# A change to a kernel

A Trainium2 kernel in raw Bass. Each change is traced through the code before it is run; then its result is given, and at the end why.

## The inputs

The reference program's inputs, by name, type and shape:

~~~text
L0_attn_x: float32 [4, 512, 128]
L0_attn_norm1_w: float32 [128]
L0_attn_norm2_w: float32 [128]
L0_attn_in_proj_w: float32 [640, 128]
L0_attn_out_proj_w: float32 [128, 128]
L0_attn_fc_w: float32 [512, 128]
L0_attn_proj_w: float32 [128, 512]
L0_ffn_w_up: float32 [512, 128]
L0_ffn_w_down: float32 [128, 512]
L1_attn_q_heads: float32 [128, 128]
L1_attn_k_heads: float32 [128, 128]
L1_attn_v_heads: float32 [128, 128]
L1_attn_output_proj: float32 [128, 128]
L1_ffn_router_w: float32 [128, 8]
L1_ffn_w1: float32 [8, 128, 512]
L1_ffn_b1: float32 [8, 512]
L1_ffn_w2: float32 [8, 512, 128]
L1_ffn_b2: float32 [8, 128]
L1_ffn_sw1: float32 [128, 512]
L1_ffn_sb1: float32 [512]
L1_ffn_sw2: float32 [512, 128]
L1_ffn_sb2: float32 [128]
L2_attn_W_qkv: float32 [128, 384]
L2_attn_b_qkv: float32 [384]
L2_attn_W_proj: float32 [128, 128]
L2_attn_b_proj: float32 [128]
L2_ffn_Win: float32 [128, 64]
L2_ffn_bin_: float32 [64]
L2_ffn_W1: float32 [64, 16]
L2_ffn_b1: float32 [64, 16]
L2_ffn_W2: float32 [64, 16]
L2_ffn_b2: float32 [64]
L2_ffn_Wout: float32 [64, 128]
L2_ffn_bout: float32 [128]
L3_attn_w_qkv: float32 [128, 384]
L3_attn_w_out: float32 [128, 128]
L3_attn_b_out: float32 [128]
L3_attn_void_q: float32 [1, 16, 1, 8]
L3_attn_void_k: float32 [1, 16, 1, 8]
L3_attn_void_v: float32 [1, 16, 1, 8]
L3_attn_attention_trace: float32 [16, 1, 1]
L3_attn_temperature_factor: float32 [16, 1, 1]
L3_ffn_ln_gamma: float32 [128]
L3_ffn_ln_beta: float32 [128]
L3_ffn_router_w: float32 [8, 128]
L3_ffn_gate_up_w: float32 [8, 512, 128]
L3_ffn_down_w: float32 [8, 128, 256]
~~~

## The kernel

This version passes the check below. Parts that the changes do not touch are left out, as marked.

~~~python
from contextlib import ExitStack
import numpy as np
import concourse.bass as bass
from concourse import mybir
F32 = mybir.dt.float32
BF16 = mybir.dt.bfloat16
U32 = mybir.dt.uint32
I32 = mybir.dt.int32
ALU = mybir.AluOpType
ACT = mybir.ActivationFunctionType
AX = mybir.AxisListType
P = 128
D = 128
B, S = 4, 512
NT = B * S // P
CT = S // P
H, HD = 16, 8
G, R = 4, 4
E = 8
SCAN = 64
CAP = 640
ROW = D + 1
NOWHERE = 4 * B * S
ET = CAP // P
HALF = CAP // 2
SLOTS = E * CAP
ROW3 = D + 2
PARTS3 = 2
TOKENS3 = B * S // PARTS3
TILES = 2 * NT // PARTS3 + E - 1
# ... lines 31 to 41 stand in the diff
GATE_SLOTS = {82: 2, 84: 4, 85: 4, 86: 4, 87: 4, 88: 5, 90: 3, 91: 4, 92: 4, 93: 4, 94: 4, 115: 2, 117: 4, 118: 4, 119: 4, 120: 4, 121: 5, 123: 1, 124: 5}
POS_SLOTS, SHARE_SLOTS, EXP_SLOTS = {90: 0, 123: 1}, {92: 0, 124: 1}, {83: 0, 116: 1}
GROUP1 = [range(0, 8), range(8, 12), range(12, 16)]
INSIDE1_SLOTS = {"tr": 39, "out": 41, "st": 42, "ln": 45, "r.tr": 47, "lg": 49}
GATE1_SLOTS = {82: 4, 84: 4, 85: 4, 86: 4, 87: 5, 89: 4, 90: 4, 91: 4, 115: 2, 117: 4, 118: 4, 119: 4, 120: 5, 122: 4, 123: 4, 124: 4}
EXP1_SLOTS, POS1_SLOTS, GATE1_FROM = {83: 0, 116: 1}, {89: 0, 122: 1}, {0: 0, 115: 1}
FIRST1_SLOTS = {**{93 + j: [j] for j in range(8)}, **{125 + j: [8 + j] for j in range(4)}}
SECOND1_SLOTS = {**{105 + j: [j] for j in range(8)}, 132: [8, 9], 133: [10, 11]}
# ... lines 50 to 60 stand in the diff
BEHIND_TILES = {20: range(0, 3), 21: range(3, 6), 22: range(6, 8)}
RES = float(1.0 / np.sqrt(2.0))
EPS32 = float(np.finfo(np.float32).eps)
NEG = -1.0e30
NCOMBO = 72
NLIN = 9
# ... lines 67 to 69 left out
WHOLE = B
# ... lines 71 to 77 left out
NORM_V = "{0}.bn {0}.mv {0}.ln"
# ... lines 79 to 82 left out
VECTOR_STEPS = words(" ".join([
# ... lines 84 to 88 left out
    "o3.tot o3.bn o3.mv r3.lg o3.ln",
    "e.first e.tot", NORM_V.format("e")]))
SCALAR_STEPS = words(" ".join([
    "m.sq m.xT m.k m.a m.g m.v m.qq m.lnq m.rq m.sq2 m.xT2", numbered("m.h", 4), "t.xT", numbered("t.h", 4), "t.hh",
    "p1.xT p1.q p1.k o1.xT r1.xT", numbered("sh.h", 4), EXPERTS_A, "p2.xT p2.q p2.k",
    "o2.xT ch.xT", numbered("ch.h", NJ), "p3.xT p3.q p3.k o3.xT r3.ln r3.xT r3.row"]))
# ... lines 95 to 102 left out
CHOICES = ("{0}max {0}sub {0}sum {0}rcp {0}prob {0}amax {0}aeq {0}arank {0}abest {0}apick {0}not {0}rest {0}bmax {0}beq {0}brank {0}bbest {0}bpick "
           "{0}one {0}two {0}k1 {0}at1 {0}p2 {0}s2 {0}own1 {0}slot1 {0}to1 {0}k2 {0}at2 {0}own2 {0}slot2 {0}to2")
GATES = " ".join(["{0}max {0}sub {0}sum {0}eps {0}rcp {0}prob {0}clip", PICK.format("{0}a"), "{0}m1 {0}rest", PICK.format("{0}b"),
                  "{0}both {0}m2 {0}s0 {0}s1 {0}at{1} {0}o0 {0}o1 {0}d0 {0}d1 {0}to"])
TILE_STEPS = "{0}n {0}le {0}to {0}ge {0}e {0}expert {0}w {0}own {0}skip {0}at {0}row"
# ... lines 108 to 113 left out
SCALAR_WHOLE = words("q0.exp q1.exp x2 q2.exp vk.t vk.w g0.exp g1.exp g2.exp")
# ... lines 115 to 117 left out
LAYER0_SCALAR = words("sq xT k a g v q hm sq2 xT2 h0 h1 h2 h3 t.xT t.h0 t.h1 t.h2 t.h3 p.xT p.q p.k")
LAYER0_VECTOR = words("ss xn decay memory y x1 ss2 xn2 tot ln t.xn ssp t.tot t.ln split values")
# ... lines 120 to 126 left out
COMBINE_VECTOR, COMBINE_VECTOR_TURNS = words("tot ln split values"), "010313021201RR3RRRRRRRR32RRR2R"
COMBINE_GPSIMD, COMBINE_GPSIMD_TURNS = words("rs"), "R0RR132RRRRRRR"
LAYER2_TENSOR, LAYER2_TENSOR_TURNS = words("o.tr o.out c.tr c.s c.out p.tr p.qk p.v p.vs"), "13103202110302312020101310021RR2R3RRRR2R3RRR3R32RR"
LAYER2_SCALAR, LAYER2_SCALAR_TURNS = words("o.xT c.xT h0 h1 h2 h3 h4 h5 h6 h7 p.xT p.q p.k"), "1302111111101301020030000232222222333330310011222333"
LAYER2_VECTOR, LAYER2_VECTOR_TURNS = words("o.tot o.ln c.tot c.ln split values scores"), "1310203211002021310103RRRRRR2R2RRR3R323RRR"
# ... lines 132 to 135 left out
    def __init__(self, sem, engine, chunk_steps, whole_steps, last_only=()):
# ... lines 137 to 140 left out
    def did(self, c, name):
        assert self.order[c][self.count[c]] == name, (c, name, self.order[c][self.count[c]])
        self.count[c] += 1
        return self.sems[c], 1
# ... lines 145 to 147 left out
    at, ramp = [0] * B, -LEAD
# ... lines 149 to 157 left out
def build_program(nc, args, out):
    ctx = ExitStack()
    with ctx:
# ... lines 161 to 164 left out
        V = Steps(sem, "vector", VECTOR_STEPS, VECTOR_WHOLE, words("x1.y0 x1.y1 x1.y2"))
# ... lines 166 to 168 left out
        vec, act, pool, pe, sp = nc.vector, nc.scalar, nc.gpsimd, nc.tensor, nc.sync
# ... lines 170 to 172 left out
        VPAD = sb("VPAD", [P, UNITS * CT * R * 32])
        W0 = sb("W0", [P, 3584])
        PS = ctx.enter_context(nc.psum_tensor("PS", [P, 8, 512], F32))
        def view(base, at, shape, dt=F32, parts=P):
# ... lines 177 to 184 left out
        def bank(i):
            return PS[:, i, :]
# ... lines 187 to 219 left out
        OQ = [view(arena, slot_at[s], [R, S], BF16) for s in range(NB)]
        OK = [view(arena, slot_at[s] + 1024, [R, S], BF16) for s in range(NB)]
# ... lines 222 to 224 left out
        MQ = [view(arena, max_at[s], [S], BF16) for s in range(NB)]
        MK = [view(arena, max_at[s] + 256, [S], BF16) for s in range(NB)]
        PB = view(arena, lanes[2].big, [2, R, S])
        VP = view(VPAD, 0, [UNITS, CT, R * 32]).rearrange("p u j (r d) -> p u j r d", r=R)
        W1E = view(VPAD, 0, [E, 512])
        W2E = view(VPAD, 4096, [E, 4, D])
        WE3 = view(VPAD, 0, [E * 768])
        x3 = [view(arena, lanes[3].big + 1024 + ROW3 * i, [ROW3]) for i in range(NTILE)]
        xT3 = [view(arena, lanes[0].tiles + ROW3 * NTILE + P * i, [P]) for i in range(4)]
        gate3, h3 = ([view(arena, lanes[1].tiles + n + 256 * i, [256]) for i in range(4)] for n in (0, 1024))
        hT3 = [view(arena, lanes[2].tiles + 256 * i, [256]) for i in range(4)]
        y3 = [view(arena, lanes[3].big + 2304 + D * i, [D]) for i in range(NBACK)]
# ... lines 237 to 248 left out
        cst["ident"], cst["headmean"] = sb("c_ident", [P, P])[:], sb("c_headmean", [P, P])[:]
        bf = {n: sb("b_" + n, [P, P], BF16) for n in ("ident",) + masks}
        ident = cst["ident"]
# ... lines 252 to 276 left out
        rw3, lng = sb("rw3", [P, E]), sb("lng", [P, 2])
# ... lines 278 to 281 left out
        counts, expert, begin = sb("counts", [P, E, 16]), sb("expert", [P, TILES]), sb("begin", [P, TILES])
        ahead, own3 = sb("ahead", [P, TILES, E]), sb("own3", [P, TILES, E])
        expert_at, row_at = sb("expert_at", [P, PARTS3 * TILES], I32), sb("row_at", [P, PARTS3 * TILES], I32)
# ... lines 285 to 301 left out
        tile_in, returned3 = [sem(f"tile_in{i}") for i in range(NTILE)], [sem(f"returned3_{i}") for i in range(NBACK)]
        turned3, multiplied3, back_turned3, summed3 = (sem(n) for n in ("turned3", "multiplied3", "back_turned3", "summed3"))
        copied3, gated3, stored3, silu3, hidden3, named3 = (
            sem(n) for n in ("copied3", "gated3", "stored3", "silu3", "hidden3", "named3"))
# ... lines 306 to 395 left out
        def sync_program():
# ... lines 397 to 556 left out
            def rows_behind(part, experts):
                sp.wait_ge(*V.at(WHOLE, f"t{part}.tail"))
                for e in experts:
                    at = nc.values_load(tail_at[0:1, part * E + e:part * E + e + 1], engines=[mybir.EngineType.SP], min_val=0, max_val=SLOTS3 - P,
                                        skip_runtime_bounds_check_because="a count is at most the tokens of the part")
                    load(zeroed3[part], slots3[bass.ds(at, P)], zeros[:])
            rows_behind(0, range(E))
            for t in range(ALL3):
# ... lines 565 to 576 left out
                at = nc.values_load(row_at[0:1, t:t + 1], engines=[mybir.EngineType.SP], min_val=0, max_val=SLOTS3 - P,
                                    skip_runtime_bounds_check_because="the row is clamped to the last tile of the table")
# ... lines 579 to 587 left out
        def tensor_program():
# ... lines 589 to 592 left out
            def product(c, b, w, x, name):
                pe.matmul(bank(b), w, x, start=True, stop=True).then_inc(*T.did(c, name))
            def token_major(c, b, lhs, rhs, nf, name):
                for j in range(CT):
                    for f in range(nf):
                        mm = pe.matmul(PS[:, b, j * D:(j + 1) * D], lhs(f, j), rhs(f), start=(f == 0), stop=(f == nf - 1))
                mm.then_inc(*T.did(c, name))
# ... lines 600 to 622 left out
            def layer0(slot):
                pe.wait_ge(ident_in, 16)
                for step, c in taken(LAYER0_TENSOR, LAYER0_TENSOR_TURNS):
# ... lines 626 to 673 left out
                    elif step == "pr":
                        pe.wait_ge(*A.at(c, "m.h3"))
# ... lines 676 to 689 left out
                    elif step == "dn":
                        pe.wait_ge(*A.at(c, "t.h3"))
                        token_major(c, L.A, lambda f, j: L.hT[:, f, j * P:(j + 1) * P], lambda f: w_dn[:, f, :], 4, "t.dn")
                    elif step == "sum":
                        pe.wait_ge(*PO.at(c, "t.s1"))
                        for j in range(CT):
                            mm = pe.matmul(PS[:, L.B, j:j + 1], L.hsq[:, 0, j * P:(j + 1) * P], ones[:, 0:1], start=True, stop=True)
                        mm.then_inc(*T.did(c, "t.sum"))
# ... lines 698 to 705 left out
            def attention(a):
# ... lines 707 to 721 left out
                def maxima(job):
# ... lines 723 to 729 left out
                    for i in range(2):
                        rows = slice(32 * (2 * rp + i), 32 * (2 * rp + i) + 32)
                        mm = pe.matmul(PS[:, b + i, 0:nk], MQ[s][rows, qt * P:(qt + 1) * P], MK[s][rows, 0:nk], start=True, stop=True)
                    if o["qk"]:
                        for i in range(2):
                            mm = pe.matmul(PS[:, b + i, qt * P:(qt + 1) * P], bf["ident"][:], bf[o["qk"]][:],
                                           start=False, stop=True, skip_group_check=True)
                    mm.then_inc(ring_filled, 1)
# ... lines 738 to 742 left out
                def scores(job):
# ... lines 744 to 754 left out
                    for i in range(2):
                        r, b = 2 * rp + i, score_bank(score_use[a, job] + i)
                        mm = pe.matmul(PS[:, b, q0:S], OK[s][:, r, kt * P:(kt + 1) * P], OQ[s][:, r, q0:S],
                                       start=True, stop=True)
                        if o["kq"]:
                            mm = pe.matmul(PS[:, b, kt * P:(kt + 1) * P], bf["ident"][:], bf[o["kq"]][:],
                                           start=False, stop=True, skip_group_check=True)
                        mm.then_inc(scored, 1)
                def values(block):
# ... lines 764 to 770 left out
                    for r in range(R):
                        mm = pe.matmul(PS[32 * r:32 * r + 32, 7, q0:S], VP[:, u, kt, r, :], PB[:, kt % 2, r, q0:S],
                                       start=(kt == 0), stop=True, skip_group_check=True)
                    mm.then_inc(valued, 1)
                def output(u):
                    b = ring_banks("output", u)
                    pe.wait_ge(evacuated, a * UNITS + u + 1)
                    for j in range(CT):
                        mm = pe.transpose(PS[:, b, j * P:(j + 1) * P], oT[:, j * P:(j + 1) * P], ident)
                    mm.then_inc(ring_filled, 1)
# ... lines 781 to 797 left out
            def inside1(t):
# ... lines 799 to 805 left out
                elif step == "r.tr":
                    pe.wait_ge(*V.at(c, "o1.ln"))
# ... lines 808 to 818 left out
            def places1(g):
                tiles, n = GROUP1[g], len(GROUP1[g])
                first, second, count = places_of(g)
                for pos, M in ((first, M1b), (second, M2b)):
                    mm = pe.matmul(pos, bf["tri"][:], M[:, tiles.start:tiles.stop], start=True, stop=True)
                    for j in range(tiles.stop - 1):
                        i = max(j - tiles.start + 1, 0)
                        mm = pe.matmul(pos[:, i:n], onesb[:], M[:, j:j + 1].broadcast_to([P, n - i, E]), start=False, stop=True, skip_group_check=True)
                for j in range(tiles.stop):
                    mm = pe.matmul(count, onesb[:], M1b[:, j], start=(j == 0), stop=(j == tiles.stop - 1))
                return mm
            def inside3(t):
# ... lines 831 to 837 left out
                elif step == "r.tr":
                    pe.wait_ge(*A.at(c, "r3.ln"))
# ... lines 840 to 852 left out
            def turn3(b, src):
                for j in range(CT):
                    mm = pe.transpose(PS[:, b, j * P:(j + 1) * P], src[:, j, :], ident)
                return mm
            def out3(c, b, w):
                for j in range(CT):
                    mm = pe.matmul(PS[:, b, j * D:(j + 1) * D], lanes[c].xT[:, j * P:(j + 1) * P], w, start=True, stop=True)
                return mm
            def logits3(c, b, w):
                for j in range(CT):
                    mm = pe.matmul(PS[:, b, j * E:(j + 1) * E], lanes[c].xT[:, j * P:(j + 1) * P], w[:], start=True, stop=True)
                return mm
            def after_attention1():
                pe.wait_ge(shared_in, 32)
                pe.wait_ge(*ring_freed[ring_use[0, "output", UNITS - 1]])
                for name in words(AFTER1_TENSOR):
# ... lines 869 to 874 left out
                    elif step == "r.tr":
                        pe.wait_ge(*V.at(c, "o1.ln"))
# ... lines 877 to 894 left out
                    else:
                        pe.wait_ge(*A.at(c, "sh.h3"))
# ... lines 897 to 928 left out
            def expert1_tile(e, j):
# ... lines 930 to 934 left out
                for f in range(4):
                    mm = pe.matmul(expert1_out(e, j), lanes[k].eh[:, f, j * P:(j + 1) * P], W2E[:, e, f, :], start=(f == 0), stop=(f == 3))
                if j == 4:
                    mm.then_inc(*T.did(k, f"x{r}.o4"))
                elif j == 3:
                    mm.then_inc(*T.did(k, f"x{r}.o"))
                elif e == E - 1:
                    mm.then_inc(*T.did(k, f"x{r}.o{j}"))
            def void_weights():
                pe.wait_ge(l3w_in, 16 * 2)
                pe.transpose(PS[:, 6, 0:D], w3qkv[:, 0:D], ident).then_inc(*T.did(WHOLE, "vk.t"))
# ... lines 946 to 948 left out
            def void_scores(c):
                L = lanes[c]
                pe.wait_ge(*A.at(c, "p3.k"))
                for j in range(CT):
                    mm = pe.matmul(PS[:, L.A, j * H:(j + 1) * H], L.xT[:, j * P:(j + 1) * P], vkw[:], start=True, stop=True)
                mm.then_inc(*T.did(c, "p3.vs"))
            def combine_and_prep(slot):
# ... lines 956 to 960 left out
                for step, c in taken(COMBINE_TENSOR, COMBINE_TENSOR_TURNS):
# ... lines 962 to 964 left out
                    if step == "tr":
                        turned_input(c, "p2", "cb.ln")
# ... lines 967 to 973 left out
            def layer2(slot):
                for step, c in taken(LAYER2_TENSOR, LAYER2_TENSOR_TURNS):
# ... lines 976 to 985 left out
                    elif step == "c.tr":
                        pe.wait_ge(*V.at(c, "o2.ln"))
# ... lines 988 to 994 left out
                    elif step == "p.tr":
                        turned_input(c, "p3", "ch.ln")
# ... lines 997 to 1002 left out
            def places3(g):
                tiles, first = GROUP3[g], GROUP_PART[g] * NT // 2
                n = len(tiles)
                pos = PS[:, counts_bank(g), 0:n * E + E].rearrange("p (j e) -> p j e", e=E)
                mm = pe.matmul(pos[:, 0:n], bf["tri"][:], M1b[:, tiles.start:tiles.stop], start=True, stop=True)
                for j in range(first, tiles.stop - 1):
                    i = max(j - tiles.start + 1, 0)
                    mm = pe.matmul(pos[:, i:n], onesb[:], M1b[:, j:j + 1].broadcast_to([P, n - i, E]),
                                   start=False, stop=True, skip_group_check=True)
                for j in range(first, tiles.stop if g != 1 else first):
                    mm = pe.matmul(pos[:, n], onesb[:], M1b[:, j], start=(j == first), stop=(j == tiles.stop - 1))
                return mm
            def last_chunk3(step):
# ... lines 1016 to 1021 left out
                elif step == "r.tr":
                    pe.wait_ge(*A.at(c, "r3.ln"))
                    turn3(b, lanes[c].rows[:, 0, :, 0:D]).then_inc(*T.did(c, "r3.tr"))
                elif step == "lg":
                    pe.wait_ge(*A.at(c, "r3.xT"))
                    logits3(c, b, rw3).then_inc(*T.did(c, "r3.lg"))
                elif step == "pos2":
# ... lines 1029 to 1072 stand in the diff
            attend = [attention(a) for a in range(3)]
            layer0(attend[0])
            for t in rest(LAYER0_TENSOR_TURNS):
                attend[0](t)
            after_attention1()
            experts1()
# ... lines 1079 to 1086 left out
        def scalar_program():
            def evacuate(c, tag, b, dst, name=None):
                act.wait_ge(*T.at(c, tag))
                act.copy(dst, bank(b)).then_inc(*A.did(c, name))
            def activated(c, tag, b, dst, func, name, **kw):
                act.wait_ge(*T.at(c, tag))
                act.activation(dst, bank(b), func, **kw).then_inc(*A.did(c, name))
            def blank_rows(a, c):
                act.wait_ge(*PO.at(WHOLE, "zeros"))
                act.wait_ge(*(T.at(c, "t.sum"), V.at(c, "cb.tot"), T.at(c, "ch.out"))[a])
                act.copy(view(arena, lanes[c].big, [2 * R * S]), zeros[:, 0:1].broadcast_to([P, 2 * R * S])).then_inc(blanked[c], 1)
            def operand(c, tag, n, scale, bias):
# ... lines 1099 to 1101 left out
                act.activation(L.parts[:, n, 0, :], bank(b), ACT.Identity, scale=scale, bias=bias)
                act.activation(L.pair[:, n, :], bank(b), ACT.Identity, scale=scale, bias=bias).then_inc(*A.did(c, f"{tag}.{part}"))
            def layer0():
                act.dma_start(w_in, args["L0_attn_in_proj_w"]).then_inc(win_in, 16)
                act.dma_start(n1[:], args["L0_attn_norm1_w"]).then_inc(win_in, 16)
                act.dma_start(ident, args["c_ident"]).then_inc(ident_in, 16)
                act.wait_ge(*PO.at(WHOLE, "eps"))
                for step, c in taken(LAYER0_SCALAR, LAYER0_SCALAR_TURNS):
                    L = lanes[c]
                    M = L.tmp
# ... lines 1112 to 1135 left out
                    elif step in ("h0", "h1", "h2", "h3"):
# ... lines 1137 to 1140 left out
                    elif step in ("t.h0", "t.h1", "t.h2", "t.h3"):
                        n = int(step[3])
                        activated(c, f"t.u{n}", (L.A, L.B)[n % 2], L.hT[:, n, :], ACT.Gelu, f"t.h{n}")
                        if n == 3:
                            act.wait_ge(*A.at(c, "t.h3"))
# ... lines 1146 to 1154 left out
            def attention(a):
# ... lines 1156 to 1172 left out
                def evacuation(u):
# ... lines 1174 to 1176 left out
                    act.copy(oT, bank(7)).then_inc(evacuated, 1)
# ... lines 1178 to 1188 left out
            def inside1(t):
                step, c = inside(0, t)
                if step in ("tr", "r.tr"):
                    use = ring_use[0, step, c]
                    act.wait_ge(ring_filled, use + 1)
                    act.copy(lanes[c].xT, bank(2 * (use % 2))).then_inc(*A.did(c, "o1.xT" if step == "tr" else "r1.xT"))
                if t in EXP1_SLOTS:
                    exponential1(EXP1_SLOTS[t])
            def exponential1(g):
                act.wait_ge(*V.at(WHOLE, f"q{g}.sub"))
                group = LG[:, GROUP1[g].start:GROUP1[g].stop]
                act.activation(group, group, ACT.Exp).then_inc(*A.did(WHOLE, f"q{g}.exp"))
            def inside3(t):
                step, c = inside(2, t)
                if step in ("tr", "r.tr"):
                    use = ring_use[2, step, c]
                    act.wait_ge(ring_filled, use + 1)
                    if step == "tr":
                        act.copy(lanes[c].xT, bank(2 * (use % 2))).then_inc(*A.did(c, "o3.xT"))
                    else:
                        act.activation(lanes[c].xT, bank(2 * (use % 2)), ACT.Identity, scale=lng[:, 0:1], bias=lng[:, 1:2]).then_inc(*A.did(c, "r3.xT"))
                elif step == "r.ln":
                    row3(c)
                elif step == "row":
                    act.copy(lanes[c].rows[:, 1, :, 0:D], lanes[c].rows[:, 0, :, 0:D]).then_inc(*A.did(c, "r3.row"))
                if t in EXP_SLOTS:
                    exponential3(EXP_SLOTS[t])
            def row3(c):
# ... lines 1217 to 1221 left out
                t.then_inc(*A.did(c, "r3.ln"))
            def after_attention1():
                act.wait_ge(moe_in, 16 * 4)
                for name in words(AFTER1_SCALAR):
# ... lines 1226 to 1233 left out
                    elif step == "row":
                        act.wait_ge(*V.at(c, "o1.ln"))
                        for j in range(CT):
                            t = act.copy(X2[j][:, 0:D], L.X[:, j, :])
# ... lines 1238 to 1259 left out
            def expert1_turned(e):
# ... lines 1261 to 1263 left out
                act.copy(L.exT[:, 0:512], bank(L.A)).then_inc(*A.did(k, f"x{r}.xT"))
                act.copy(L.exT[:, 512:CAP], PS[:, L.B, 0:CAP - 512]).then_inc(*A.did(k, f"x{r}.xT4"))
# ... lines 1266 to 1272 left out
            def void_weights():
                act.wait_ge(*T.at(WHOLE, "vk.t"))
                act.copy(turned_wq[:], PS[:, 6, 0:D]).then_inc(*A.did(WHOLE, "vk.t"))
                act.wait_ge(*T.at(WHOLE, "vk.w"))
                act.copy(vkw[:], PS[:, 6, D:D + H]).then_inc(*A.did(WHOLE, "vk.w"))
# ... lines 1278 to 1310 left out
            def exponential3(g):
                act.wait_ge(*V.at(WHOLE, f"g{g}.sub"))
                group = LG[:, GROUP3[g].start:GROUP3[g].stop]
                act.activation(group, group, ACT.Exp).then_inc(*A.did(WHOLE, f"g{g}.exp"))
            def last_chunk3(step):
# ... lines 1316 to 1318 left out
                elif step == "r.xT":
                    activated(c, "r3.tr", L.A, L.xT, ACT.Identity, "r3.xT", scale=lng[:, 0:1], bias=lng[:, 1:2])
                elif step == "row":
                    act.copy(L.rows[:, 1, :, 0:D], L.rows[:, 0, :, 0:D]).then_inc(*A.did(c, "r3.row"))
                elif step == "r.ln":
                    row3(c)
# ... lines 1325 to 1345 stand in the diff
            experts1()
            combine_and_prep()
            attention(1)
            layer2()
            attention(2)
            experts3()
        def vector_program():
# ... lines 1353 to 1356 left out
            def statistics(c, src, tag):
# ... lines 1358 to 1365 left out
            def normalised(c, src, dst, tag):
# ... lines 1367 to 1370 left out
                t.then_inc(*V.did(c, tag + ".ln"))
# ... lines 1372 to 1379 left out
            def head_values(c, tag, bias=None):
                L = lanes[c]
                vec.wait_ge(*T.at(c, tag + ".v"))
                for j in range(CT):
                    o = VP[:, c * G:(c + 1) * G, j, :, 0:HD]
                    i = chunk_of(L.B)[:, j, :].rearrange("p (g r d) -> p g r d", g=G, r=R)
                    if bias is None:
# ... lines 1387 to 1404 left out
            def layer0(slot):
                vec.wait_ge(*PO.at(WHOLE, "heads"))
                for step, c in taken(LAYER0_VECTOR, LAYER0_VECTOR_TURNS):
# ... lines 1408 to 1411 left out
                    M = L.tmp
                    first = M["heads"].rearrange("p (c s) -> p c s", s=SCAN)[:, :, 0:1]
# ... lines 1414 to 1421 left out
                    elif step == "decay":
# ... lines 1423 to 1425 left out
                        vec.tensor_scalar(M["clamped"], M["a"], 0.6, 0.9995, ALU.max, ALU.min).then_inc(*V.did(c, "m.cl"))
                        vec.wait_ge(*V.at(c, "m.cl"))
                        vec.tensor_copy(M["cut"], M["clamped"]).then_inc(*V.did(c, "m.cut"))
                        vec.tensor_copy(first, M["clamped"].rearrange("p (c s) -> p c s", s=SCAN)[:, :, 0:1]).then_inc(*V.did(c, "m.heads"))
# ... lines 1430 to 1435 left out
                    elif step == "memory":
# ... lines 1437 to 1441 left out
                        vec.tensor_tensor_scan(M["cut"], M["clamped"], M["u"], 0.0, ALU.mult, ALU.add).then_inc(*V.did(c, "m.mem"))
                    elif step == "y":
                        vec.wait_ge(*A.at(c, "m.rq"))
                        vec.tensor_tensor(M["q"], bank(L.B), M["q"], ALU.mult).then_inc(*V.did(c, "m.qn"))
# ... lines 1446 to 1471 left out
                    elif step == "t.xn":
                        vec.wait_ge(*PO.at(c, "t.rs"))
                        vec.wait_ge(*V.at(c, "m.ln"))
# ... lines 1475 to 1613 left out
            def choices1(g):
                tag, n, own = f"q{g}.", len(GROUP1[g]), slice(GROUP1[g].start, GROUP1[g].stop)
                lg, m1, m2, other, m = LG[:, own], M1[:, own], M2[:, own], G2[:, 0:n], mk[:, 0:n]
                over_all = m.unsqueeze(2).broadcast_to([P, n, E])
                if g == 0:
                    vec.wait_ge(const_in, 16 * 3)
                    vec.tensor_scalar(slot_row[:, 0], rank[:], -float(CAP), float(CAP * E - 2 * SLOTS), ALU.mult, ALU.add).then_inc(*V.did(WHOLE, "row1"))
# ... lines 1621 to 1631 left out
                vec.wait_ge(*A.at(WHOLE, tag + "exp"))
# ... lines 1633 to 1649 left out
                vec.tensor_copy(M1b[:, own], m1).then_inc(*V.did(WHOLE, tag + "one"))
                yield
                vec.tensor_copy(M2b[:, own], m2).then_inc(*V.did(WHOLE, tag + "two"))
# ... lines 1653 to 1657 left out
                first, second, count = places_of(g)
                p2, k2 = P2[:, own], K2[:, 0:n]
                vec.scalar_tensor_tensor(m1, first, float(CAP), m1, ALU.is_lt, ALU.mult).then_inc(*V.did(WHOLE, tag + "k1"))
                yield
                vec.tensor_tensor(other, first, slot_row[:, 0].unsqueeze(1).broadcast_to([P, n, E]), ALU.add).then_inc(*V.did(WHOLE, tag + "at1"))
# ... lines 1663 to 1675 left out
                vec.tensor_scalar(scatter_to[:, 0, own], slot[:, 0:n], 2.0 * SLOTS, None, ALU.add).then_inc(*V.did(WHOLE, tag + "to1"))
                yield
                vec.scalar_tensor_tensor(k2, k2, float(CAP), m2, ALU.is_lt, ALU.mult).then_inc(*V.did(WHOLE, tag + "k2"))
# ... lines 1679 to 1688 left out
                vec.tensor_scalar(scatter_to[:, 1, own], kept[:, 0:n], 2.0 * SLOTS, None, ALU.add).then_inc(*V.did(WHOLE, tag + "to2"))
# ... lines 1690 to 1705 left out
            def shares1():
                vec.wait_ge(*V.at(WHOLE, "total"))
                vec.scalar_tensor_tensor(M2[:], P2[:], float(CAP), M2[:], ALU.is_lt, ALU.mult).then_inc(*V.did(WHOLE, "mask2"))
# ... lines 1709 to 1846 left out
            def gates3(g):
# ... lines 1848 to 1858 left out
                vec.wait_ge(*A.at(WHOLE, tag + "exp"))
# ... lines 1860 to 1882 left out
                vec.tensor_tensor(M1b[:, j0:j0 + n], m1, m2, ALU.add).then_inc(*V.did(WHOLE, tag + "both"))
# ... lines 1884 to 1899 left out
                vec.tensor_tensor(rest2, pos, base3[:, part].unsqueeze(1).broadcast_to([P, n, E]), ALU.add).then_inc(*V.did(WHOLE, tag + "at"))
# ... lines 1901 to 1918 left out
                vec.tensor_copy(to3[:, :, j0:j0 + n], place3[:, :, j0:j0 + n]).then_inc(*V.did(WHOLE, tag + "to"))
                yield
            def tiles3(part):
                tag, own = f"t{part}.", slice(part * TILES, (part + 1) * TILES)
                every = [P, TILES, E]
# ... lines 1924 to 1930 left out
                vec.tensor_reduce(passed[:], ahead[:, 0:E], AX.X, ALU.add).then_inc(*V.did(WHOLE, tag + "to"))
                yield
                vec.wait_ge(*V.at(WHOLE, tag + "to"))
                vec.tensor_tensor(ahead[:], tile3[:, 0].unsqueeze(2).broadcast_to(every), passed[:].unsqueeze(1).broadcast_to(every), ALU.is_ge
                                  ).then_inc(*V.did(WHOLE, tag + "ge"))
                yield
                vec.wait_ge(*V.at(WHOLE, tag + "ge"))
# ... lines 1938 to 1944 stand in the diff
                vec.wait_ge(*V.at(WHOLE, tag + "w"))
                vec.tensor_tensor(own3[:], ahead[:], weigh[:].unsqueeze(1).broadcast_to(every), ALU.mult).then_inc(*V.did(WHOLE, tag + "own"))
                yield
                vec.wait_ge(*V.at(WHOLE, tag + "own"))
                vec.tensor_reduce(begin[:], own3[:], AX.X, ALU.add).then_inc(*V.did(WHOLE, tag + "skip"))
                yield
                vec.wait_ge(*V.at(WHOLE, tag + "skip"))
                vec.tensor_tensor(begin[:], begin[:], tile3[:, 1 + part], ALU.add).then_inc(*V.did(WHOLE, tag + "at"))
                yield
                vec.wait_ge(*V.at(WHOLE, tag + "at"))
                vec.tensor_scalar(row_at[:, own], begin[:], float(SLOTS3 - P), None, ALU.min).then_inc(*V.did(WHOLE, tag + "row"))
# ... lines 1956 to 1961 left out
            def last_chunk3(step):
                c, L = 3, lanes[3]
                if step == "tot":
# ... lines 1965 to 1967 left out
                    statistics(c, L.tot, "o3")
# ... lines 1969 to 1971 left out
            def end_step(c, step):
                L = lanes[c]
                if step == "first":
                    vec.wait_ge(found3[c], 32)
                    vec.scalar_tensor_tensor(L.tot, L.X, 2.0, L.found[:, 0], ALU.mult, ALU.add).then_inc(*V.did(c, "e.first"))
                elif step == "tot":
                    vec.wait_ge(*V.at(c, "e.first"))
                    vec.tensor_tensor(L.tot, L.tot, L.found[:, 1], ALU.add).then_inc(*V.did(c, "e.tot"))
                elif step == "statistics":
                    vec.wait_ge(*V.at(c, "e.tot"))
                    statistics(c, L.tot, "e")
# ... lines 1983 to 2008 stand in the diff
                    for n in range(steps):
                        next(gates[g])
                    if beat in TAIL_NORMS:
                        c = TAIL_NORMS[beat]
                        normalised(c, lanes[c].tot, lanes[c].X, "o3")
                    if beat in END_BEATS:
                        end_step(*END_BEATS[beat])
                assert [next(g, None) for g in gates] == [None] * len(GROUP3)
                left = range(2, B)
                for c in left:
                    for step in ("first", "tot", "statistics"):
                        end_step(c, step)
                    if c > left.start:
                        end_step(c - 1, "normalised")
                end_step(B - 1, "normalised")
# ... lines 2024 to 2041 left out
        def gpsimd_program():
# ... lines 2043 to 2148 left out
            def second_ids1(g):
                own = slice(GROUP1[g].start, GROUP1[g].stop)
                pool.wait_ge(scattered[g], 16 * len(GROUP1[g]))
                pool.tensor_copy(X[:, own, D], token_rows[:, 1, own]).then_inc(*PO.did(WHOLE, f"ids1_{g}"))
            def second1(j, row):
# ... lines 2154 to 2157 left out
                pool.indirect_dma_start(slots_x, bass.IndirectOffsetOnAxis(ap=scatter_to[:, 1, j:j + 1], axis=0),
                                        row, None, bounds_check=SLOTS - 1, oob_is_err=False).then_inc(scattered[g], 16)
# ... lines 2160 to 2169 left out
            def after_attention1():
                norm(3, "o1")
                pool.wait_ge(*V.at(3, "o1.ln"))
# ... lines 2173 to 2180 left out
            def experts1():
                for r in range(2):
                    for k in range(B):
                        pool.wait_ge(expert_x[k], 16 * (r + 1))
                        pool.tensor_scalar(lanes[k].back[:, r], lanes[k].ex[:, :, D], 1.0, float(NOWHERE), ALU.mult, ALU.add
                                           ).then_inc(*PO.did(k, f"x{r}.id"))
                    for k in range(B):
                        pool.wait_ge(*PO.at(k, f"x{r}.id"))
                        for j in range(ET):
                            pool.wait_ge(*V.at(k, f"x{r}.y4" if (r, k) < (1, B - 1) else ("x1.y0", "x1.y1", "x1.y2", "x1.y", "x1.y4")[j]))
                            pool.indirect_dma_start(rows_y, bass.IndirectOffsetOnAxis(ap=lanes[k].back[:, r, j:j + 1], axis=0),
# ... lines 2192 to 2198 left out
            def layer2(slot):
# ... lines 2200 to 2202 left out
                for step, c in taken(LAYER2_GPSIMD, LAYER2_GPSIMD_TURNS):
# ... lines 2204 to 2208 left out
                    elif step == "c.xb":
                        pool.wait_ge(*V.at(c, "o2.ln"))
# ... lines 2211 to 2230 left out
            def scatter3(i):
                j, n = i // 2, i % 2
                c, g = j // CT, [j in tiles for tiles in GROUP3].index(True)
                if i % (2 * CT) == 0:
                    pool.wait_ge(*PO.at(c, "r3.sh"))
                    pool.wait_ge(*A.at(c, "r3.row"))
                    pool.wait_ge(*V.at(WHOLE, f"g{g}.to"))
                pool.indirect_dma_start(slots3, bass.IndirectOffsetOnAxis(ap=to3[:, n, j:j + 1], axis=0), lanes[c].rows[:, n, j % CT, :], None,
                                        bounds_check=SLOTS3 - 1, oob_is_err=False).then_inc(scattered3[g], 16)
            def inside3(t):
                step, c = inside(2, t)
                if t in BIAS_SLOTS:
                    pool.wait_ge(*V.at(BIAS_SLOTS[t], "p3.low"))
                    biased(BIAS_SLOTS[t], "o3", b3o)
                if step == "st":
                    roots3(c)
                if t in SHARE_SLOTS:
                    shares3(SHARE_SLOTS[t])
# ... lines 2249 to 2260 stand in the diff
                    norm(END_TILES[t], "e")
                pool.wait_ge(named3, t + 1)
                pool.wait_ge(stored3, t + 1)
# ... lines 2264 to 2285 stand in the diff
            def attention(a):
                o = ATT[a]
                def max_rows(u):
                    k = a * UNITS + u
                    if o["void"]:
                        pool.wait_ge(void_low, u + 1)
# ... lines 2292 to 2321 left out
                def slot(t):
                    job = max_job(t)
                    if job is not None and job % 8 == 7:
                        max_rows(job // 8)
                    if turned_unit(t) is not None:
                        row_of_maxima(turned_unit(t))
                    if o["void"] and exp_job(t) is not None and t % 8 == 4:
# ... lines 2329 to 2353 left out
def layout(x):
# ... lines 2355 to 2422 left out
    for s in range(3):
        own, behind = pos // P == s, pos // P > s
# ... lines 2425 to 2430 left out
    for s in range(4):
        own, behind = pos // P == s, pos // P > s
# ... lines 2433 to 2450 left out
~~~

## The check

Each version is built for the chip and then run in the instruction-level simulator with its race detector on. The run must end, and the outputs must be finite and agree with the reference within bounds. A version can fail by a data race, a semaphore race, a deadlock, NaN or inf, wrong values, a read of memory that it has not written, or a refusal by the build. The simulator fills memory that was never written with NaN and refuses most reads of bytes that still belong to an earlier tile.

## Change 1, to the kernel above

~~~diff
--- before.py
+++ after.py
@@ -31,11 +31,11 @@
 PLACES3 = TOKENS3 + P
 SLOTS3 = PARTS3 * E * PLACES3 + P
 ALL3 = PARTS3 * TILES
-END_BEATS = {39: (0, "first"), 40: (0, "tot"), 41: (0, "statistics"), 43: (0, "normalised"),
-             44: (1, "first"), 45: (1, "tot"), 46: (1, "statistics"), 48: (1, "normalised")}
+END_BEATS = {40: (0, "first"), 41: (0, "tot"), 42: (0, "statistics"), 44: (0, "normalised"),
+             45: (1, "first"), 46: (1, "tot"), 47: (1, "statistics"), 49: (1, "normalised")}
 END_TILES = {39: 0, 44: 1}
 NTILE, NBACK = 8, 16
-AHEAD3 = 4
+WIDE3 = 6 * D
 INSIDE = 3
 INSIDE_SLOTS = {"tr": 39, "out": 41, "st": 42, "r.ln": 45, "r.tr": 47, "lg": 49, "row": 50}
 BIAS_SLOTS = {20: 0, 52: 1, 84: 2, 116: 3}
@@ -50,11 +50,11 @@
 IDS1_SLOTS = {104: 0, 131: 1}
 AFTER1_TENSOR = "3.tr 0.f01 3.out 1.f01 0.f2 0.f3 2.f01 3.r.tr 1.f2 1.f3 0.sum 3.lg 2.f2 2.f3 1.sum 3.pos 2.sum 3.f01 3.f2 3.f3 3.sum"
 AFTER1_SCALAR = "3.xT 0.h0 0.h1 1.h0 1.h1 0.h2 0.h3 2.h0 2.h1 3.r.xT 3.row 1.h2 1.h3 2.h2 3.exp 2.h3 3.h0 3.h1 3.h2 3.h3"
-TAIL_TENSOR = {0: "tr", 1: "out", 4: "r.tr", 5: "lg", 9: "pos2"}
-TAIL_SCALAR = {0: "xT", 3: "r.ln", 4: "r.xT", 6: "exp", 8: "row"}
-TAIL_VECTOR = {1: "tot", 5: "lg"}
-TAIL_NORMS = {14: 3, 15: 0, 17: 1, 19: 2}
-TAIL_GATES = {5: (2, 2), 6: (2, 6), 7: (2, 6), 8: (2, 6), 9: (2, 3), 10: (2, 8), 11: (2, 5), 12: (2, 6)}
+TAIL_TENSOR = {0: "tr", 1: "out", 5: "r.tr", 6: "lg", 10: "pos2"}
+TAIL_SCALAR = {0: "xT", 5: "r.ln", 6: "r.xT", 8: "exp", 10: "row"}
+TAIL_VECTOR = {1: "tot", 6: "lg"}
+TAIL_NORMS = {15: 3, 16: 0, 18: 1, 20: 2}
+TAIL_GATES = {6: (2, 2), 7: (2, 6), 8: (2, 6), 9: (2, 6), 10: (2, 3), 11: (2, 8), 12: (2, 5), 13: (2, 6)}
 TAIL_SCATTERS = {8: 2}
 GROUP3 = [range(0, 8), range(8, 12), range(12, 16)]
 GROUP_PART = [0, 1, 1]
@@ -1029,44 +1029,46 @@
                     pe.wait_ge(*V.at(WHOLE, "g2.both"))
                     places3(2).then_inc(*T.did(WHOLE, "g2.pos"))
             def experts3():
-                def expert_of(t):
+                def weights_of(t):
                     if t % TILES == 0:
                         pe.wait_ge(*V.at(WHOLE, f"t{t // TILES}.row"))
-                    return nc.values_load(expert_at[0:1, t:t + 1], engines=[mybir.EngineType.PE], min_val=0, max_val=E - 1,
-                                          skip_runtime_bounds_check_because="the expert is clamped to the last one")
+                    at = nc.values_load(expert_at[0:1, t:t + 1], engines=[mybir.EngineType.PE], min_val=0, max_val=(E - 1) * WIDE3,
+                                        skip_runtime_bounds_check_because="the expert is clamped to the last one")
+                    return WE3[:, bass.ds(at, WIDE3)]
                 pe.wait_ge(ffn3_in, 16 * 2 * E)
                 pe.wait_ge(*ring_freed[-1])
-                experts = {0: expert_of(0)}
-                for beat in range(ALL3 + 3):
-                    if 1 <= beat <= ALL3:
-                        t = beat - 1
+                weights = {}
+                for beat in range(ALL3 + 4):
+                    if 2 <= beat < ALL3 + 2:
+                        t = beat - 2
                         if t >= 3:
                             pe.wait_ge(hidden3, t - 2)
                         pe.wait_ge(copied3, t + 1)
-                        pe.matmul(bank(2 * (t % 3) + 1), xT3[t % 4], WE3[:, bass.ds(experts[t] * 768, 512)], start=True, stop=True
-                                  ).then_inc(multiplied3, 1)
+                        pe.matmul(bank(2 * (t % 3) + 1), xT3[t % 4], weights[t][:, 0:4 * P], start=True, stop=True).then_inc(multiplied3, 1)
                     if beat < ALL3:
                         t = beat
-                        if t >= 3:
-                            pe.wait_ge(gated3, t - 2)
                         pe.wait_ge(tile_in[t % NTILE], 16 * (t // NTILE + 1))
-                        pe.transpose(PS[:, 2 * (t % 3), 0:P], x3[t % NTILE][:, 0:D], ident).then_inc(turned3, 1)
-                        if t + 1 < ALL3:
-                            experts[t + 1] = expert_of(t + 1)
-                    if beat >= 3:
-                        t = beat - 3
+                        if t >= 2:
+                            pe.wait_ge(copied3, t - 1)
+                        pe.transpose(PS[:, 2 * (t % 2), 0:P], x3[t % NTILE][:, 0:D], ident).then_inc(turned3, 1)
+                    if 1 <= beat <= ALL3:
+                        weights[beat - 1] = weights_of(beat - 1)
+                    if beat >= 4:
+                        t = beat - 4
                         if t >= 1:
                             pe.wait_ge(stored3, t)
                         pe.wait_ge(gated3, t + 1)
                         for f in range(2):
-                            mm = pe.matmul(PS[:, 7, t % 4 * D:t % 4 * D + D], hT3[t % 4][:, f * P:(f + 1) * P],
-                                           WE3[:, bass.ds(experts[t] * 768 + 512 + f * D, D)], start=(f == 0), stop=(f == 1))
+                            mm = pe.matmul(PS[:, 7, 0:D], hT3[t % 4][:, f * P:(f + 1) * P],
+                                           weights[t][:, 4 * P + f * D:4 * P + (f + 1) * D], start=(f == 0), stop=(f == 1))
                         mm.then_inc(summed3, 1)
-                    if 2 <= beat < ALL3 + 2:
-                        t = beat - 2
+                    if 3 <= beat < ALL3 + 3:
+                        t = beat - 3
+                        if t >= 1:
+                            pe.wait_ge(gated3, t)
                         pe.wait_ge(hidden3, t + 1)
                         for f in range(2):
-                            mm = pe.transpose(PS[:, 2 * (t % 3), P + f * P:2 * P + f * P], h3[t % 4][:, f * P:(f + 1) * P], ident)
+                            mm = pe.transpose(PS[:, 4, f * P:(f + 1) * P], h3[t % 4][:, f * P:(f + 1) * P], ident)
                         mm.then_inc(back_turned3, 1)
                     if beat in TAIL_TENSOR:
                         last_chunk3(TAIL_TENSOR[beat])
@@ -1325,21 +1327,21 @@
                 else:
                     exponential3(2)
             def experts3():
-                for beat in range(ALL3 + 1):
+                for beat in range(ALL3 + 3):
                     if beat in TAIL_SCALAR:
                         last_chunk3(TAIL_SCALAR[beat])
-                    if beat < ALL3:
-                        t = beat
+                    if 2 <= beat < ALL3 + 2:
+                        t = beat - 2
                         if t >= 4:
                             act.wait_ge(hidden3, t - 3)
                         act.wait_ge(multiplied3, t + 1)
                         act.activation(gate3[t % 4], PS[:, 2 * (t % 3) + 1, 0:256], ACT.Silu, scale=x3[t % NTILE][:, D:D + 1]).then_inc(silu3, 1)
-                    if beat >= 1:
-                        t = beat - 1
+                    if beat >= 3:
+                        t = beat - 3
                         if t >= 4:
                             act.wait_ge(summed3, t - 3)
                         act.wait_ge(back_turned3, t + 1)
-                        act.copy(hT3[t % 4], PS[:, 2 * (t % 3), P:3 * P]).then_inc(gated3, 1)
+                        act.copy(hT3[t % 4], PS[:, 4, 0:2 * P]).then_inc(gated3, 1)
             layer0()
             attention(0)
             after_attention1()
@@ -1938,7 +1940,7 @@
                 vec.tensor_reduce(expert[:], ahead[:], AX.X, ALU.add).then_inc(*V.did(WHOLE, tag + "e"))
                 yield
                 vec.wait_ge(*V.at(WHOLE, tag + "e"))
-                vec.tensor_scalar(expert_at[:, own], expert[:], float(E - 1), None, ALU.min).then_inc(*V.did(WHOLE, tag + "expert"))
+                vec.tensor_scalar(expert_at[:, own], expert[:], float(E - 1), float(WIDE3), ALU.min, ALU.mult).then_inc(*V.did(WHOLE, tag + "expert"))
                 yield
                 vec.scalar_tensor_tensor(weigh[:], need[:], -float(P), base3[:, PARTS3 + part], ALU.mult, ALU.add).then_inc(*V.did(WHOLE, tag + "w"))
                 yield
@@ -1983,26 +1985,30 @@
                 else:
                     normalised(c, L.tot, L.X, "e")
             def experts3():
-                for beat in range(ALL3 + 3):
+                for beat in range(ALL3 + 4):
                     if beat < ALL3:
                         t = beat
+                        i = t % NBACK
                         if t >= 4:
                             vec.wait_ge(multiplied3, t - 3)
                         vec.wait_ge(turned3, t + 1)
-                        vec.tensor_scalar(xT3[t % 4], PS[:, 2 * (t % 3), 0:P], lng[:, 0:1], lng[:, 1:2], ALU.mult, ALU.add).then_inc(copied3, 1)
-                    if 1 <= beat <= ALL3:
-                        t = beat - 1
+                        vec.tensor_scalar(xT3[t % 4], PS[:, 2 * (t % 2), 0:P], lng[:, 0:1], lng[:, 1:2], ALU.mult, ALU.add).then_inc(copied3, 1)
+                        if t >= NBACK:
+                            vec.wait_ge(returned3[i], 16 * (t // NBACK))
+                        vec.wait_ge(tile_in[t % NTILE], 16 * (t // NTILE + 1))
+                        vec.tensor_scalar(name3[:, i:i + 1], x3[t % NTILE][:, D + 1:D + 2], 1.0, float(NOWHERE), ALU.mult, ALU.add).then_inc(named3, 1)
+                    if 2 <= beat < ALL3 + 2:
+                        t = beat - 2
                         if t >= 4:
                             vec.wait_ge(back_turned3, t - 3)
                         vec.wait_ge(silu3, t + 1)
-                        vec.scalar_tensor_tensor(h3[t % 4], PS[:, 2 * (t % 3) + 1, 256:512], x3[t % NTILE][:, D:D + 1], gate3[t % 4], ALU.mult, ALU.mult
-                                                 ).then_inc(hidden3, 1)
-                    if beat >= 3:
-                        t = beat - 3
+                        vec.scalar_tensor_tensor(h3[t % 4], PS[:, 2 * (t % 3) + 1, 256:512], x3[t % NTILE][:, D:D + 1], gate3[t % 4], ALU.mult, ALU.mult).then_inc(hidden3, 1)
+                    if beat >= 4:
+                        t = beat - 4
                         if t >= NBACK:
                             vec.wait_ge(returned3[t % NBACK], 16 * (t // NBACK))
                         vec.wait_ge(summed3, t + 1)
-                        vec.tensor_copy(y3[t % NBACK], PS[:, 7, t % 4 * D:t % 4 * D + D]).then_inc(stored3, 1)
+                        vec.tensor_copy(y3[t % NBACK], PS[:, 7, 0:D]).then_inc(stored3, 1)
                     if beat in TAIL_VECTOR:
                         last_chunk3(TAIL_VECTOR[beat])
                     g, steps = TAIL_GATES.get(beat, (0, 0))
@@ -2249,12 +2255,6 @@
                 for at, g in SHARE_SLOTS.items():
                     if 0 <= t - at - 1 < 2 * len(GROUP3[g]):
                         scatter3(2 * GROUP3[g].start + t - at - 1)
-            def name_of(t):
-                i = t % NBACK
-                if t >= NBACK:
-                    pool.wait_ge(returned3[i], 16 * (t // NBACK))
-                pool.wait_ge(tile_in[t % NTILE], 16 * (t // NTILE + 1))
-                pool.tensor_scalar(name3[:, i:i + 1], x3[t % NTILE][:, D + 1:D + 2], 1.0, float(NOWHERE), ALU.mult, ALU.add).then_inc(named3, 1)
             def row_back(t):
                 i = t % NBACK
                 if t in END_TILES:
@@ -2264,22 +2264,13 @@
                 pool.indirect_dma_start(rows_y, bass.IndirectOffsetOnAxis(ap=name3[:, i:i + 1], axis=0), y3[i], None,
                                         bounds_check=2 * B * S - 1, oob_is_err=False).then_inc(returned3[i], 16)
             def experts3():
-                for t in range(AHEAD3):
-                    name_of(t)
                 roots3(3)
-                named = AHEAD3
                 for t in range(ALL3):
                     if t in TAIL_SCATTERS:
                         g = TAIL_SCATTERS[t]
                         shares3(g)
                         for i in range(2 * GROUP3[g].start, 2 * GROUP3[g].stop):
                             scatter3(i)
-                            if i % 2 and named < TILES:
-                                name_of(named)
-                                named += 1
-                    if named < (TILES if t < max(TAIL_SCATTERS) else ALL3) and named - t < NBACK - 1:
-                        name_of(named)
-                        named += 1
                     row_back(t)
                 for c in range(2, B):
                     norm(c, "e")
~~~

### Trace

1. Hunks in order.
- Constants: `END_BEATS` moves one beat later, `AHEAD3` goes, `WIDE3 = 6 * D` = 768 comes.
- `TAIL_*`: tensor entries from "r.tr" on, vector "lg", gates and norms move +1. Scalar "r.ln", "r.xT", "exp", "row" move +2. `TAIL_SCATTERS` stays.
- Tensor `experts3`: 50 beats; stages at t = beat (transpose), beat-1 (register), beat-2 (first product), beat-3 (back-transpose), beat-4 (second product). Banks 0/2, 1/3/5, 4, 7.
- Scalar `experts3`: silu at beat-2, copy of bank 4 into `hT3` at beat-3.
- `tiles3`: `expert_at` holds min(expert, 7) * 768.
- Vector `experts3`: copy and name at beat, hidden at beat-2, store at beat-4; it now writes `name3` and increments `named3`.
- GpSimd: `name_of` and all its calls go; `row_back` keeps `wait_ge(named3, t + 1)` and `wait_ge(stored3, t + 1)`.

2. Sizes: TILES = 2*16/2 + 7 = 23, ALL3 = 46. Vector beats are 0..49, so `END_BEATS` 49 still runs. On the tensor queue the last stages are product t=45 at beat 47, back-transpose at 48 and second product at 49. Scalar's loop runs 0..48: silu 45 at 47, copy 45 at 48. Every stage reaches t=45.

3. Banks 0/2. The transpose of t writes `PS[:, 2 * (t % 2), 0:P]`. Its last reader is Vector's copy of t-2. `pe.wait_ge(copied3, t - 1)` is t-1 copies, covering tile t-2. For t=2 it asks 1; for t=45 it asks 44. The copy reads the same `2 * (t % 2)`. Closed.

4. Banks 1/3/5. Product t waits `hidden3, t - 2`, so tile t-3 is done. Hidden follows `silu3, t + 1`, so Scalar's read of that bank is finished too, and the two readers are never in the bank together.

5. Bank 4 has one buffer. For t≥1 the back-transpose waits `gated3, t`, the copy of tile t-1. The copy waits `back_turned3, t + 1`. At t=0 the bank may hold attention scores; `pe.wait_ge(*ring_freed[-1])` precedes all beats, and tile 0's route through silu on Scalar follows attention's Scalar work in that strict FIFO. Hidden 0 waits for silu 0, and the back-transpose waits for hidden 0. Closed.

6. Bank 7, columns 0:128. Second product t waits `stored3, t`; Vector reads after `summed3, t + 1`. Could the bits be disturbed between f=0 and f=1? Those two matmuls are adjacent, and only the first has start, so it clears and the second accumulates, as the Trainium skill's PSUM page has it. The banks of the tail's products are partly in left-out lines; the old pipeline already used 0..5 and 7, so this change takes no additional bank.

7. SBUF rings of 4. `xT3` write t waits `multiplied3, t - 3`; `gate3` waits `hidden3, t - 3`; `h3` waits `back_turned3, t - 3`; `hT3` waits `summed3, t - 3`. Each covers tile t-4. `y3` waits `returned3[t % NBACK]` at 16*(t//16). All hold with the new offsets, since the counts are by tile.

8. Name moved to Vector. It waits `tile_in[t % NTILE]` before reading column D+1, and `returned3[i]` at 16*(t//16) before rewriting `name3[:, i]`. For t=16, i=0: the value is 16, meaning row_back(0) is complete. GpSimd then waits `named3` 17. Does returned3 lose its ordering on GpSimd? The DMA for t=16 is issued only after Vector saw 16 and bumped `named3`, so the order is transitive. Arithmetic is x*1 + 8192, exact in fp32, and each tile gets one increment.

9. x3 reuse: the sync lines at 565-576 are left out, so the exact wait is unseen. `named3` still counts tiles. Name t precedes hidden t on Vector's FIFO, so either semaphore's count at t-7 carries a sensible meaning; the hidden count also implies the silu read and transpose are done. For a wait on hidden alone, an in-flight name read is not a concern either: name t is earlier on the same engine and hidden t's increment covers it, whatever the held completions between.

10. Registers. `expert_at` is 0..5376; `max_val` is 7*768 = 5376; 5376+768 = 6144, the width of `WE3`. Slices 0:512 and 512+f*128 equal the former offsets. Register t is loaded at beat t+1, first used at t+2, last used at t+4: four live, where the old code kept five. Tile 23 waits `t1.row` at beat 24; the gates end at Vector beat 13.

11. Does the beat schedule cycle? The tensor queue at beat b needs copied b-2, hidden b-3 (Vector beat b-1), stored b-5 (Vector b-1), gated b-4 (Scalar b-1). Apart from the tail's steps, Vector and Scalar at b need of the tensor queue only beat b before its tail, and each other within b in the order silu then hidden. No cycle for b=0, 10 or 49.

12. Tail. "tot" is at Vector beat 1; `roots3(3)` is first on GpSimd. "r.ln" starts Scalar beat 5, and tensor "r.tr" ends beat 5 waiting for it; Scalar beat 4 needs only tensor 4. "r.xT" starts Scalar 6, tensor "lg" ends 6, Vector "lg" follows at 6. Gates do 2 steps at 6. Suspicion: at beat 7 the sum step waits for `g2.exp`, which is only at Scalar beat 8. Scalar 7 needs silu 5 and copy 4, from tensor beat 7, which needs stored 2 and hidden 4 (Vector 6). Vector's beat-7 hidden and store precede the gates. So Scalar reaches beat 8 while Vector waits, with exp first in that beat. Closed.

13. "pos2" at tensor 10 waits `g2.both`. Gate steps and this entry move by one together, and tensor beat 11 is not needed by Vector's beat-10 gates. GpSimd's scatter at t=8 needs `r3.row` (Scalar 10) and `g2.to` (Vector at most 13). Meanwhile Vector needs `returned3` only from beat 16, for tile 0, already issued. Tile 23's load needs that scatter, well before beat 23.

14. End. Pool norm(0) before row_back(39) needs statistics at Vector 42 and row_back(38), stored at 42. Normalised at 44 then finds it. Chunk 1: statistics 47, row_back(43) stored at 47, normalised 49. If the found rows are loaded after tile 45's load, that needs hidden 37 at Vector beat 39, before the first end step at 40. Normals 15, 16, 18, 20 follow "lg" at 6, which keeps the `V.did` order for lane 3.

15. The riskiest new access is Vector's read of `x3` and write of `name3`; `vec.wait_ge(tile_in[...])`, `vec.wait_ge(returned3[i], ...)` and GpSimd's `named3` wait close it. The single-buffered banks 4 and 7 are closed by `gated3, t` and `stored3, t`. Residual doubt lies in the unseen sync lines and the tail's bank choice. The forecast is a pass.

Verdict before the run: it passes the check (chance of passing: 88 in 100).

### Result

The version passed the check. It also gave the right result on a Trainium2 chip.

## Why change 1 passed

A near version failed with a data race:

~~~text
PsumBankConflict: PSUM bank conflict (core 0): DVE READ(PS) and the earlier PE WRITE(PS) both use PSUM bank 0, partitions 0-31, and nothing orders them: the earlier instruction is PE instruction #4496 and engine DVE is only synchronized with PE instructions through #4494.
Prior Instruction I-7806 :  PE Matmult out=[dt.float32@PS_set+256:[[4096, 128], [1, 128]]] in=[dt.float32@c_ident_set:[[128, 128], [1, 128]], dt.float32@arena_set+12672:[[32768, 128], [1, 128]]] start_tensor_calc=True stop_tensor_calc=True is_transpose=True tile_size=(128, 128) tile_position=(0, 0)  update:S[back_turned3]++1
[cut]
~~~

From that version to this one (the hunks that bear on the fault; one other is left out):

~~~diff
--- before.py
+++ after.py
@@ -1049,23 +1049,25 @@
                         t = beat
                         pe.wait_ge(tile_in[t % NTILE], 16 * (t // NTILE + 1))
-                        pe.transpose(PS[:, 2 * (t % 3), 0:P], x3[t % NTILE][:, 0:D], ident).then_inc(turned3, 1)
+                        if t >= 2:
+                            pe.wait_ge(copied3, t - 1)
+                        pe.transpose(PS[:, 2 * (t % 2), 0:P], x3[t % NTILE][:, 0:D], ident).then_inc(turned3, 1)
                     if 1 <= beat <= ALL3:
                         weights[beat - 1] = weights_of(beat - 1)
                     if beat >= 4:
                         t = beat - 4
-                        if t >= 4:
-                            pe.wait_ge(stored3, t - 3)
+                        if t >= 1:
+                            pe.wait_ge(stored3, t)
                         pe.wait_ge(gated3, t + 1)
                         for f in range(2):
-                            mm = pe.matmul(PS[:, 7, t % 4 * D:t % 4 * D + D], hT3[t % 4][:, f * P:(f + 1) * P],
+                            mm = pe.matmul(PS[:, 7, 0:D], hT3[t % 4][:, f * P:(f + 1) * P],
                                            weights[t][:, 4 * P + f * D:4 * P + (f + 1) * D], start=(f == 0), stop=(f == 1))
                         mm.then_inc(summed3, 1)
                     if 3 <= beat < ALL3 + 3:
                         t = beat - 3
-                        if t >= 3:
-                            pe.wait_ge(gated3, t - 2)
+                        if t >= 1:
+                            pe.wait_ge(gated3, t)
                         pe.wait_ge(hidden3, t + 1)
                         for f in range(2):
-                            mm = pe.transpose(PS[:, 2 * (t % 3), P + f * P:2 * P + f * P], h3[t % 4][:, f * P:(f + 1) * P], ident)
+                            mm = pe.transpose(PS[:, 4, f * P:(f + 1) * P], h3[t % 4][:, f * P:(f + 1) * P], ident)
                         mm.then_inc(back_turned3, 1)
                     if beat in TAIL_TENSOR:
@@ -1340,5 +1342,5 @@
                             act.wait_ge(summed3, t - 3)
                         act.wait_ge(back_turned3, t + 1)
-                        act.copy(hT3[t % 4], PS[:, 2 * (t % 3), P:3 * P]).then_inc(gated3, 1)
+                        act.copy(hT3[t % 4], PS[:, 4, 0:2 * P]).then_inc(gated3, 1)
             layer0()
             attention(0)
@@ -1991,5 +1993,5 @@
                             vec.wait_ge(multiplied3, t - 3)
                         vec.wait_ge(turned3, t + 1)
-                        vec.tensor_scalar(xT3[t % 4], PS[:, 2 * (t % 3), 0:P], lng[:, 0:1], lng[:, 1:2], ALU.mult, ALU.add).then_inc(copied3, 1)
+                        vec.tensor_scalar(xT3[t % 4], PS[:, 2 * (t % 2), 0:P], lng[:, 0:1], lng[:, 1:2], ALU.mult, ALU.add).then_inc(copied3, 1)
                         if t >= NBACK:
                             vec.wait_ge(returned3[i], 16 * (t // NBACK))
~~~

The easiest place to break is one PSUM bank shared by a TensorE write and a VectorE read. In the near version `PS[:, 2 * (t % 3), P + f * P:2 * P + f * P]` ran three beats after its tile's front transpose, so tile 0's back-transpose followed tile 3's front transpose, both in bank 0. Vector's copy waited only for `turned3`, and nothing held the back-transpose until that copy ended.

The message shows this: a DVE read of bank 0 against a PE transpose at `PS_set+256` updating `back_turned3`, ordered only through #4494. Likely #4494 is tile 3's front transpose and #4496 is tile 0's second back-transpose. Disjoint columns do not help. The PSUM page and the message both count by bank and 32 partitions.

Here `PS[:, 4, f * P:(f + 1) * P]` keeps back-transposes out of banks 0 and 2. `copied3, t - 1` guards reuse of those two, and `gated3, t` guards bank 4. The original kernel lagged two beats, so at modulus 3 the banks differed, and its own tile's turn came after `hidden3`.

The near version also let bank 7 be rewritten after only `stored3, t - 3`. This version waits `stored3, t`, as the original did. No run shows that second conflict.

The trace in hindsight. The forecast was right. Steps 3 and 5 together decided it: fronts in banks 0 and 2 behind `copied3, t - 1`, backs in bank 4 behind `gated3, t`. Step 6 closed bank 7 with `stored3, t`. The trace never set a back-transpose against Vector's read of another tile in the same bank; its bank assignments exclude it all the same.

The beats, 46 tiles, 5376, 6144, 8192 and four live registers recount correctly.

Step 9 rested on left-out sync lines, and its "held completions between" was asserted, not shown. Step 14's found-row order was conditional on left-out lines, and step 6 left the tail's banks open. For the simulator the pass settles these doubts; the chip run shows a right result, not each ordering.

To carry over. When a software pipeline's stage lag changes, recompute for every beat which tiles share a PSUM bank modulo the buffer count. Then check that a semaphore orders each TensorE write against any other engine's read of that bank and quadrant, even at disjoint columns.
